# A change to a kernel

A Trainium2 kernel in raw Bass for eight cores. Each change is traced through the code before it is run; then its result is given, and at the end why.

## The inputs

From the reference program:

~~~python
kernel_name = 'mk_seq_preln_d1_jaxref_1024_325dd4'
def setup_inputs(seed: int = 0):
    np.random.seed(seed)
    _w = jnp.asarray
    def _L0_attn_setup():
        import jax, jax.numpy as jnp
        import numpy as np
        DIM = 1024
        HEADS = 16
        GROUPS = 4
        DIM_HEAD = 64
        INNER = HEADS * DIM_HEAD
        KV_DIM = 2 * DIM_HEAD * GROUPS
        B, N = (4, 2048)
        EPS = 1e-06
        def _layernorm(x, scale, bias, eps=EPS):
            mu = jnp.mean(x, axis=-1, keepdims=True)
            var = jnp.mean(jnp.square(x - mu), axis=-1, keepdims=True)
            return (x - mu) * jax.lax.rsqrt(var + eps) * scale + bias
        key = jax.random.key(seed)
        ks = jax.random.split(key, 10)
        lecun = lambda k, shape: jax.random.normal(k, shape, jnp.float32) * (1.0 / np.sqrt(shape[0]))
        return {'x': jax.random.normal(ks[0], (B, N, DIM), jnp.float32), 'ln_scale': jnp.ones((DIM,), jnp.float32), 'ln_bias': jnp.zeros((DIM,), jnp.float32), 'Wq': lecun(ks[1], (DIM, INNER)), 'Wkv': lecun(ks[2], (DIM, KV_DIM)), 'qn_scale': jnp.ones((DIM_HEAD,), jnp.float32), 'qn_bias': jnp.zeros((DIM_HEAD,), jnp.float32), 'kn_scale': jnp.ones((DIM_HEAD,), jnp.float32), 'kn_bias': jnp.zeros((DIM_HEAD,), jnp.float32), 'Wout': lecun(ks[3], (INNER, DIM))}
    _L0_attn_in = _L0_attn_setup()
    def _L0_ffn_setup():
        import jax, jax.numpy as jnp
        import numpy as np
        EMBED_DIM = 1024
        HIDDEN = 4 * EMBED_DIM
        BATCH, SEQ = (4, 4096)
        EPS = 1e-05
        def _quant_weight(w):
            s = jnp.clip(jnp.mean(jnp.abs(w)), EPS, None)
            wq = jnp.clip(jnp.round(w / s), -1.0, 1.0) * s
            return w + jax.lax.stop_gradient(wq - w)
        def _quant_act(x):
            scale = 127.0 / jnp.clip(jnp.max(jnp.abs(x), axis=-1, keepdims=True), EPS, None)
            xq = jnp.clip(jnp.round(x * scale), -128.0, 127.0) / scale
            return x + jax.lax.stop_gradient(xq - x)
        def _bitlinear(x, w):
            return jnp.einsum('bsi,oi->bso', _quant_act(x), _quant_weight(w))
        key = jax.random.key(seed)
        k1, k2, k3 = jax.random.split(key, 3)
        x = jax.random.normal(k1, (BATCH, SEQ, EMBED_DIM), dtype=jnp.float32)
        w1 = jax.random.normal(k2, (HIDDEN, EMBED_DIM), dtype=jnp.float32) * (1.0 / np.sqrt(EMBED_DIM))
        w2 = jax.random.normal(k3, (EMBED_DIM, HIDDEN), dtype=jnp.float32) * (1.0 / np.sqrt(HIDDEN))
        return {'x': x, 'w1': w1, 'w2': w2}
    _L0_ffn_in = _L0_ffn_setup()
    _d = {
        "L0_attn_x": _L0_attn_in["x"],
        "L0_attn_ln_scale": _L0_attn_in["ln_scale"],
        "L0_attn_ln_bias": _L0_attn_in["ln_bias"],
        "L0_attn_Wq": _L0_attn_in["Wq"],
        "L0_attn_Wkv": _L0_attn_in["Wkv"],
        "L0_attn_qn_scale": _L0_attn_in["qn_scale"],
        "L0_attn_qn_bias": _L0_attn_in["qn_bias"],
        "L0_attn_kn_scale": _L0_attn_in["kn_scale"],
        "L0_attn_kn_bias": _L0_attn_in["kn_bias"],
        "L0_attn_Wout": _L0_attn_in["Wout"],
        "L0_ffn_w1": _L0_ffn_in["w1"],
        "L0_ffn_w2": _L0_ffn_in["w2"],
    }
    _x0 = _d["L0_attn_x"]
    _d["L0_attn_x"] = jax.random.normal(jax.random.fold_in(jax.random.key(seed), 1), (16, 2048, 1024), dtype=_x0.dtype)
    del _x0
    return _d
~~~

## The kernel

This version passes the check below. Parts that the changes do not touch are left out, as marked.

~~~python
import numpy as np
import ml_dtypes
from contextlib import ExitStack
import concourse.bass as bass
import concourse.mybir as mybir
from concourse.bass_utils import run_bass_kernel_spmd
from concourse.alu_op_type import AluOpType as OP
F32 = mybir.dt.float32
BF16 = mybir.dt.bfloat16
F16 = mybir.dt.float16
F8 = mybir.dt.float8e4
AF = mybir.ActivationFunctionType
AX = mybir.AxisListType
NSEQ, N, D, NH, NG, DH, HID = 2, 2048, 1024, 16, 4, 64, 4096
NT = NSEQ * N // 128
NB = NSEQ * N // 512
RND = 1536.0
TABLES = "natural_log_exp_and_others"
SLOTS = {"SG": 6, "SH": 4, "LK": 8, "LX": 4, "LAO": 2, "OUT": 4}
DMA = ("CONST", "SG", "SH", "LK", "LX", "LAO", "AOS", "OUT", "SPL", "LXT", "WRO", "WRQ", "WQS", "WOS")
TILES = {1: (0, 2), 2: (2, 6), 3: (6, 10), 4: (10, 14), 5: (14, 18), 6: (18, 22), 7: (22, 26), 8: (26, 32)}
STAGE = {2: 3, 3: 7, 4: 11, 5: 15, 6: 19}
FIRST = 36
PE_JOBS = ("XT", "KV", "KT", "Q", "QT", "AT", "WO", "YT", "F1", "HT", "F2", "WS")
class Plan:
    def __init__(self):
        self.order = {e: [] for e in ("pe", "act", "dve", "pool", "sp")}
        self.count = {}
        self.value = {}
        self.bank = {}
        self.due = []
        self.now = 0
    def put(self, engine, kind, *ix):
        name = kind + (str(ix[-1] % SLOTS[kind]) if kind in SLOTS else "")
        self.count[name] = self.count.get(name, 0) + 1
        self.value[(kind, *ix)] = (name, self.count[name] * (16 if kind in DMA else 1))
        self.order[engine].append((kind, *ix))
        if kind in PE_JOBS:
            self.bank[(kind, *ix)] = len(self.bank)
    def at(self, delay, engine, kind, *ix):
        self.due.append((self.now + delay, engine, kind, *ix))
    def flush(self, until=None):
        left = []
        for k, (when, *job) in enumerate(self.due):
            if until is not None and tuple(until) in self.value:
                left = left + self.due[k:]
                break
            if when <= self.now or until is not None:
                self.put(*job)
            else:
                left.append((when, *job))
        self.due = left
    def need(self, *job):
        if job not in self.value:
            self.flush(until=job)
        assert job in self.value, job
def make_plan():
    pl = Plan()
    put, at = pl.put, pl.at
    def x_in(b):
        for T in range(4 * b, 4 * b + 4):
            put("sp", "LK", T)
            put("dve", "BN", T)
        put("act", "RX", b)
        if b < 4:
            put("dve", "NM", b)
    def x_norm(b):
        for T in range(4 * b, 4 * b + 4):
            put("act" if b < 4 else "dve", "XN", T)
    def xt(b, j):
        put("pe", "XT", b, j)
        put("act" if b < 4 else "dve", "XTE", b, j)
        if j == 3 and b > 0:
            put("sp", "SPL", b)
    def kv(T):
        put("pe", "KV", T)
        put("act", "KVE", T)
        put("pool", "KSQ", T)
        put("dve", "KRD", T)
        if T % 4 == 3:
            put("act", "RK", T // 4)
            for t in range(T - 3, T + 1):
                put("pool", "KN", t)
    def kt(b):
        put("pe", "KT", b)
        put("dve", "KTE", b)
    def q(T, h):
        if T >= 2:
            pl.need("QN", T - 2)
        put("pe", "Q", T, h)
        put("dve", "QE", T, h)
        if h == 1:
            put("pool", "QSQ", T)
            at(1, "dve", "QRD", T)
            at(1, "act", "RQ", T)
            at(2, "dve", "QN", T)
    def qt(T):
        pl.need("QN", T)
        put("pe", "QT", T)
        put("dve", "QTE", T)
    def lao(T):
        put("sp", "LAO", T)
    def at_(T):
        put("pe", "AT", T)
        put("dve", "ATE", T)
    def wo(T, h):
        pl.need("LX", T)
        if T and h == 0:
            pl.need("YQ", T - 1)
        put("pe", "WO", T, h)
        put("dve", "WOE", T, h)
        if h == 1:
            put("dve", "BN3", T)
            at(1, "act", "R3", T)
            at(1, "dve", "YQ", T)
    def yt(T):
        pl.need("YQ", T)
        put("pe", "YT", T)
        put("dve", "YTE", T)
    def f1(T, n):
        if T and n == 0:
            pl.need("HQ", T - 1)
        put("pe", "F1", T, n)
        put("dve", "F1E", T, n)
        if n == 7:
            at(1, "act", "GEL", T)
            at(2, "dve", "HQ", T)
    def ht(T, j):
        pl.need("HQ", T)
        put("pe", "HT", T, j)
        put("dve", "HTE", T, j)
    def f2(T, h, k):
        if k == 0:
            put("pe", "F2", T, h)
        else:
            pl.order["pe"].append(("F2+", T, h, k))
        if k == 3:
            put("dve", "F2E", T, h)
            if h == 1:
                put("sp", "OUT", T)
                if T + 4 < NT:
                    at(1, "sp", "LX", T + 4)
    def F1(T):
        return [(2.0, f1, T, n) for n in range(8)]
    def F2(T):
        return [(2.0, f2, T, h, k) for h in (0, 1) for k in range(4)]
    def HT(T):
        return [(0.6, ht, T, j) for j in range(4)]
    def Q(T):
        return [(2.0, q, T, h) for h in (0, 1)]
    def WO(T):
        return [(2.0, wo, T, h) for h in (0, 1)]
    def sg_user(i):
        if i < 2:
            return ("dve", "WKC", i)
        if i < 6:
            return ("pool", "WQC", i - 2)
        if i < 10:
            return ("act", "WOC", i - 6)
        if i < 42:
            return ("act" if i % 2 else "dve", "WA" if i % 2 else "WD", (i - 10) // 16, (i - 10) % 16)
        return ("dve", "WT", 0, i - 42)
    def weights(i):
        if i < 58:
            job = sg_user(i)
            if job[1] == "WQC":
                put("dve", "WQM", job[2])
            put(*job)
            if job[1] == "WQC" and job[2] == 3:
                put("sp", "WQS", 0)
            if job[1] == "WOC" and job[2] == 3:
                put("sp", "WOS", 0)
            if i in (25, 41):
                put("pe", "WS", job[2])
                put("dve", "WSE", job[2])
        else:
            put("dve", "WT", 1, i - 58)
        if 2 <= i < 54:
            put("sp", "SG", i + 4)
        if 55 <= i < 71:
            put("sp", "SH", i - 55)
    put("sp", "CONST", 0)
    put("pool", "ONES", 0)
    put("dve", "BND", 0)
    put("act", "BNA", 0)
    put("dve", "BNE", 0)
    x_in(0)
    put("sp", "SG", 0)
    put("sp", "SG", 1)
    x_norm(0)
    weights(0)
    weights(1)
    x_in(1)
    for i in range(2, 6):
        put("sp", "SG", i)
    for b in range(4):
        for j in range(4):
            xt(b, j)
        if b < 3:
            x_norm(b + 1)
            x_in(b + 2)
        for T in range(4 * b, 4 * b + 4):
            kv(T)
        weights(2 + b)
        kt(b)
    for T in range(4):
        for h in (0, 1):
            q(T, h)
        if T > 1:
            qt(T - 2)
        for i in range(3):
            weights(6 + 3 * T + i)
    qt(2)
    qt(3)
    stream = 18
    for p in range(NB + 1):
        jobs = []
        if p == 0:
            for b in range(4, 8):
                jobs += [(0.0, x_norm, b)]
                if b < 7:
                    jobs += [(0.0, x_in, b + 1)]
                jobs += [(0.6, xt, b, j) for j in range(4)]
                jobs += [(2.0, kv, T) for T in range(4 * b, 4 * b + 4)]
                jobs += [(0.6, kt, b)]
        A = 4 * (p + 1)
        if p < 2:
            jobs += [(0.0, put, "sp", "LXT", p + 1)]
            jobs += Q(A) + Q(A + 1) + [(0.6, qt, A)] + Q(A + 2) + [(0.6, qt, A + 1)] + Q(A + 3)
            jobs += [(0.6, qt, A + 2), (0.6, qt, A + 3)]
            if p == 1:
                jobs += [(0.0, put, "sp", "WRO", 1), (0.0, lao, 0), (0.0, lao, 1)]
                jobs += [(0.0, put, "sp", "LX", t) for t in range(4)]
                jobs += [(0.0, None)]
        if p:
            for T in range(*TILES[p]):
                if T == 0:
                    jobs += [(0.6, at_, 0)] + WO(0)
# ... lines 239 to 305 left out
    def __init__(self, q, plan, sems):
        self.q, self.plan, self.sems, self.passed = q, plan, sems, {}
    def wait_ge(self, *job):
        name, value = self.plan.value[job]
        if self.passed.get(name, 0) < value:
            self.q.wait_ge(self.sems[name], value)
            self.passed[name] = value
def build_program(detect_races=True):
# ... lines 314 to 317 left out
    x_in = nc.dram_tensor("x", [NSEQ * N, D], F32, kind="ExternalInput").ap()
    wq_in = nc.dram_tensor("wq", [D, D], F32, kind="ExternalInput").ap()
    wkv_in = nc.dram_tensor("wkv", [D, 512], F32, kind="ExternalInput").ap()
    wout_in = nc.dram_tensor("wout", [D, D], F32, kind="ExternalInput").ap()
    w1t_in = nc.dram_tensor("w1t", [D, HID], F32, kind="ExternalInput").ap()
    w2t_in = nc.dram_tensor("w2t", [HID, D], F32, kind="ExternalInput").ap()
    ln2_in = nc.dram_tensor("ln2", [128, 16], F32, kind="ExternalInput").ap()
    qkn_in = nc.dram_tensor("qkn", [128, 4], F32, kind="ExternalInput").ap()
    qkr_in = nc.dram_tensor("qkr", [128, 256], F32, kind="ExternalInput").ap()
    idb_in = nc.dram_tensor("idb", [128, 128], BF16, kind="ExternalInput").ap()
    idh_in = nc.dram_tensor("idh", [128, 128], F16, kind="ExternalInput").ap()
    ones_in = nc.dram_tensor("ones", [128, 128], F32, kind="ExternalInput").ap()
    y_out = nc.dram_tensor("y", [NSEQ * N, D], F32, kind="ExternalOutput").ap()
    scr_x = nc.dram_tensor("scr_x", [NB, 128, 4096], BF16).ap()
    scr_ao = nc.dram_tensor("scr_ao", [NB, 128, 4096], BF16).ap()
    scr_wq = nc.dram_tensor("scr_wq", [128, 8192], BF16).ap()
    scr_wo = nc.dram_tensor("scr_wo", [128, 8192], BF16).ap()
    def sb(name, width, dt):
        return es.enter_context(nc.sbuf_tensor(name, [128, width], dt))[:]
    W1f = sb("W1", 8 * HID, F8)
    W1 = W1f.rearrange("p (c w) -> p c w", w=HID)
    WOB = W1f.bitcast(BF16)[:, 8192:16384]
    W2f = sb("W2", 32 * D, F8)
    W2 = W2f.rearrange("p (c w) -> p c w", w=D)
    WR = sb("WR", 8192, BF16)
    WRc = WR.rearrange("p (c w) -> p c w", w=D)
    K = sb("K", 2 * 2 * N, BF16).rearrange("p (s g n) -> p s g n", s=2, g=2)
    V = sb("V", 2 * 4 * 16 * 65, BF16).rearrange("p (s g k d) -> p s g k d", s=2, g=4, k=16)
    QB = [sb(f"QB{i}", 4096, BF16) for i in range(2)]
    QBc = [a.rearrange("p (c w) -> p c w", w=512) for a in QB]
    WKV = QBc[1]
    P = sb("P", 4 * 1024, BF16).rearrange("p (k w) -> p k w", w=1024)
    AOf = sb("AO", 4 * 1024, BF16)
    AO = AOf.rearrange("p (t w) -> p t w", w=1024)
    XS = sb("XS", 2 * 1024, F32).rearrange("p (k w) -> p k w", w=1024)
    XSb = XS.rearrange("p k w -> p (k w)").bitcast(BF16)
    AOL = XSb[:, 0:2048].rearrange("p (k w) -> p k w", w=1024)
    AOT = XSb[:, 2048:4096].rearrange("p (k c w) -> p k c w", k=2, c=8)
    XQ = sb("XQ", 1024, F32)
    X2 = sb("X2", 4 * 1024, F32).rearrange("p (k w) -> p k w", w=1024)
    XC = sb("XC", 1024, F32)
    YB = sb("YB", 1024, F32)
    YQ = YB.bitcast(F16)[:, 0:1024]
    YT = YB.bitcast(BF16)[:, 1024:2048].rearrange("p (c w) -> p c w", w=128)
    KR = YB.rearrange("p (k w) -> p k w", w=256)
    KS = XC.rearrange("p (k w) -> p k w", w=256)
    H = sb("H", HID, F32)
    HQ = sb("HQ", HID, F16)
    XN = HQ.bitcast(BF16).rearrange("p (t w) -> p t w", w=1024)
    HT = sb("HT", HID, BF16)
    HTc = HT.rearrange("p (c w) -> p c w", w=128)
    HTx = HT.rearrange("p (c w) -> p c w", w=512)
    SG = [W2f.bitcast(F32)[:, 2048 * k:2048 * k + 2048] for k in range(4)] + \
        [H[:, 2048 * k:2048 * k + 2048] for k in range(2)]
    SH = [SG[4], SG[5], HQ.bitcast(F32), HT.bitcast(F32)]
    XK = [X2[:, k] for k in range(4)] + [W1f.bitcast(F32)[:, 1024 * k:1024 * k + 1024] for k in range(4)]
    QH = sb("QH", 2 * 1024, BF16).rearrange("p (k w) -> p k w", w=1024)
    KH = QH[:, 0].rearrange("p (t w) -> p t w", w=256)
    idb = sb("c_idb", 128, BF16)
    idh = sb("c_idh", 128, F16)
    ones = sb("c_ones", 128, F32)
# ... lines 379 to 382 left out
    def col(name, width):
        cols[name] = sb("s_" + name, width, F32)
        return cols[name]
# ... lines 386 to 409 left out
    PS = es.enter_context(nc.psum_tensor("PS", [128, 2 * 1024], F32))[:].rearrange("p (k w) -> p k w", w=1024)
    PV = es.enter_context(nc.psum_tensor("PV", [128, 1024], F32))[:]
    PA = es.enter_context(nc.psum_tensor("PA", [128, 1024], F32))[:]
    PVr = PV.rearrange("p (r w) -> p r w", w=512)
    def bank(dt, *job):
        k = pl.bank[job] % 2
        return PA[:, 512 * k:512 * k + 512] if dt == F32 else \
            PA.bitcast(dt)[:, 1024 * k:1024 * k + 1024]
    CONSUMER = {"XT": "XTE", "KV": "KVE", "KT": "KTE", "Q": "QE", "QT": "QTE", "AT": "ATE", "WO": "WOE",
                "YT": "YTE", "F1": "F1E", "HT": "HTE", "F2": "F2E", "WS": "WSE"}
    by_bank = {n: job for job, n in pl.bank.items()}
    sems = {name: es.enter_context(nc.semaphore("m_" + name)) for name in pl.count}
    vseq = es.enter_context(nc.semaphore("vseq"))
    aseq = es.enter_context(nc.semaphore("aseq"))
    blk = es.enter_context(nc.Block())
    def stages(T):
        return max([2] + [p + 1 for p in STAGE if STAGE[p] + 2 <= T])
    @blk.sync
    def _(q):
        sp = Queue(q, pl, sems)
        for kind, *ix in pl.order["sp"]:
            if kind == "CONST":
                for dst, src in ((idb, idb_in), (idh, idh_in), (ones, ones_in), (ln2, ln2_in),
                                 (qkn, qkn_in), (qkr, qkr_in)):
                    q.dma_start(out=dst, in_=src).then_inc(sems["CONST"], 16)
            elif kind == "SG":
                i, = ix
# ... lines 437 to 443 left out
                elif 16 <= i < 48:
                    sp.wait_ge("WA" if i % 2 else "WD", (i - 16) // 16, (i - 16) % 16)
                elif i >= 48:
                    sp.wait_ge("WT", 0, i - 48)
                if i < 2:
                    q.dma_start(out=slot.rearrange("p (c w) -> p c w", w=512),
                                in_=wkv_in[512 * i:512 * i + 512].rearrange("(c p) w -> p c w", p=128)
                                ).then_inc(sems[f"SG{i % 6}"], 16)
                elif i < 10 or 26 <= i < 42:
                    w_in, r = (wq_in, i - 2) if i < 6 else (wout_in, i - 6) if i < 10 else (w2t_in, i - 26)
                    q.dma_start(out=slot.rearrange("p (c w) -> p c w", w=1024),
                                in_=w_in[256 * r:256 * r + 256].rearrange("(c p) w -> p c w", p=128)
                                ).then_inc(sems[f"SG{i % 6}"], 16)
                else:
                    r = (i - 10) % 16
                    q.dma_start(out=slot, in_=w1t_in[128 * (r // 2):128 * (r // 2) + 128,
                                                     2048 * (r % 2):2048 * (r % 2) + 2048]
                                ).then_inc(sems[f"SG{i % 6}"], 16)
            elif kind == "SH":
                r, = ix
# ... lines 464 to 467 left out
                elif r == 2:
                    sp.wait_ge("XT", 7, 3)
                else:
                    sp.wait_ge("SPL", 7)
                    sp.wait_ge("KV", 31)
                q.dma_start(out=SH[r % 4].rearrange("p (c w) -> p c w", w=1024),
                            in_=w2t_in[256 * r:256 * r + 256].rearrange("(c p) w -> p c w", p=128)
                            ).then_inc(sems[f"SH{r % 4}"], 16)
            elif kind == "LK":
                T, = ix
                if T >= 8:
                    sp.wait_ge("XN", T - 8)
                q.dma_start(out=XK[T % 8], in_=x_in[128 * T:128 * T + 128]).then_inc(sems[f"LK{T % 8}"], 16)
            elif kind == "LX":
                T, = ix
                if T >= 4:
                    sp.wait_ge("OUT", T - 4)
                else:
                    sp.wait_ge("XN", 31)
                q.dma_start(out=X2[:, T % 4], in_=x_in[128 * T:128 * T + 128]).then_inc(sems[f"LX{T % 4}"], 16)
            elif kind == "AOS":
                p, = ix
                sp.wait_ge("NRM", 8 * p + 7)
                q.dma_start(out=scr_ao[p], in_=AOf).then_inc(sems["AOS"], 16)
            elif kind == "LAO":
                T, = ix
                sp.wait_ge("AOS", T // 4)
                sp.wait_ge("QN", 4 * stages(T) + 3)
                if T >= 2:
                    sp.wait_ge("AT", T - 2)
                q.dma_start(out=AOL[:, T % 2], in_=scr_ao[T // 4, :, 1024 * (T % 4):1024 * (T % 4) + 1024]
                            ).then_inc(sems[f"LAO{T % 2}"], 16)
            elif kind == "SPL":
                b, = ix
                sp.wait_ge("XTE", b, 3)
                q.dma_start(out=scr_x[b], in_=HT).then_inc(sems["SPL"], 16)
            elif kind == "LXT":
                b, = ix
                sp.wait_ge("SPL", b)
                if b == 1:
                    sp.wait_ge("KV", 31)
                else:
                    sp.wait_ge("S", 128 * (b - 1) - 1)
                q.dma_start(out=QB[b % 2], in_=scr_x[b]).then_inc(sems["LXT"], 16)
            elif kind == "WQS":
                sp.wait_ge("WQC", 3)
# ... lines 514 to 527 left out
            elif kind == "OUT":
                T, = ix
                sp.wait_ge("F2E", T, 1)
                q.dma_start(out=y_out[128 * T:128 * T + 128], in_=X2[:, T % 4]).then_inc(sems[f"OUT{T % 4}"], 16)
        for T in range(NT - 4, NT):
            sp.wait_ge("OUT", T)
    @blk.tensor
    def _(q):
        pe = Queue(q, pl, sems)
        def free(kind, *ix):
            n = pl.bank[(kind, *ix)]
            if n >= 2:
                was, *wix = by_bank[n - 2]
                pe.wait_ge(CONSUMER[was], *wix)
        q.wait_ge(sems["CONST"], 96)
        for kind, *ix in pl.order["pe"]:
            if kind == "S":
# ... lines 545 to 550 left out
                pe.wait_ge("QTE", 4 * p + 3)
                pe.wait_ge("KTE", 4 * s + kt // 4)
                for r in (0, 1):
                    ins = q.matmul(out=PS[:, i % 2, 512 * r:512 * r + 512],
                                   lhsT=K[64 * r:64 * r + 64, s, pr, 128 * kt:128 * kt + 128],
                                   rhs=QBc[p % 2][64 * r:64 * r + 64, c], start=True, stop=True)
                ins.then_inc(sems["S"], 1)
            elif kind == "PV":
# ... lines 559 to 562 left out
                pe.wait_ge("EXP", i)
                pe.wait_ge("KVE", 16 * s + kt)
                pe.wait_ge("ONES", 0)
                if kt == 0 and u:
                    pe.wait_ge("NRM", u - 1)
# ... lines 568 to 574 left out
            elif kind == "XT":
# ... lines 576 to 579 left out
                for c in (0, 1):
                    for t in range(4):
                        ins = q.transpose(out=o[:, 512 * c + 128 * t:512 * c + 128 * t + 128],
                                          in_=XN[:, t, 256 * j + 128 * c:256 * j + 128 * c + 128], identity=idb)
                ins.then_inc(sems["XT"], 1)
            elif kind == "KV":
                T, = ix
                b, t = divmod(T, 4)
                free("KV", T)
                pe.wait_ge("XTE", b, 3)
                pe.wait_ge("WKC", 1)
                o = bank(F32, "KV", T)
                xn = QBc[0] if b == 0 else HTx
                for c in range(8):
                    ins = q.matmul(out=o, lhsT=xn[:, c, 128 * t:128 * t + 128], rhs=WKV[:, c],
                                   start=(c == 0), stop=(c == 7))
                ins.then_inc(sems["KV"], 1)
            elif kind == "KT":
                b, = ix
                free("KT", b)
                pe.wait_ge("KN", 4 * b + 3)
                o = bank(BF16, "KT", b)
                for pr in (0, 1):
# ... lines 603 to 622 left out
                ins.then_inc(sems["Q"], 1)
            elif kind == "QT":
                T, = ix
                free("QT", T)
                pe.wait_ge("QN", T)
                o = bank(BF16, "QT", T)
                for c in range(8):
# ... lines 630 to 632 left out
            elif kind == "AT":
                T, = ix
# ... lines 635 to 651 left out
            elif kind == "YT":
                T, = ix
                free("YT", T)
                pe.wait_ge("YQ", T)
                o = bank(F16, "YT", T)
                for c in range(8):
# ... lines 658 to 670 left out
            elif kind == "HT":
# ... lines 672 to 675 left out
                for c in range(8):
                    ins = q.transpose(out=o[:, 128 * c:128 * c + 128],
                                      in_=HQ[:, 1024 * j + 128 * c:1024 * j + 128 * c + 128], identity=idh)
                ins.then_inc(sems["HT"], 1)
            elif kind in ("F2", "F2+"):
                T, h, k = (*ix, 0) if kind == "F2" else ix
# ... lines 682 to 698 left out
                         start=True, stop=True).then_inc(sems["WS"], 1)
    @blk.scalar
    def _(q):
        act = Queue(q, pl, sems)
        seq = [0]
        def then(ins):
            ins.then_inc(aseq, 1)
            seq[0] += 1
            q.wait_ge(aseq, seq[0])
        for kind, *ix in pl.order["act"]:
            if kind == "EXP":
                i, = ix
                act.wait_ge("S", i)
                if i >= 4:
                    act.wait_ge("PV", i - 4)
                act.wait_ge("BNE", 0)
                q.activation(out=P[:, i % 4], in_=PS[:, i % 2], func=AF.Exp, bias=nbnd[:, 0:1],
                             scale=0.125).then_inc(sems["EXP"], 1)
            elif kind == "GEL":
                T, = ix
                q.preload_act_table_set("gelu_and_others")
                act.wait_ge("F1E", T, 7)
                q.activation(out=H, in_=H, func=AF.Gelu).then_inc(sems["GEL"], 1)
                q.preload_act_table_set(TABLES)
            elif kind == "BNA":
                act.wait_ge("BND", 0)
# ... lines 725 to 734 left out
            elif kind == "XN":
                T, = ix
                b, t = divmod(T, 4)
                act.wait_ge("NM", b)
                if b:
                    act.wait_ge("XT", b - 1, 3)
                q.activation(out=XN[:, t], in_=XK[T % 8], func=AF.Identity, bias=nmx[:, T:T + 1],
                             scale=rx[:, T:T + 1]).then_inc(sems["XN"], 1)
            elif kind == "XTE":
                b, j = ix
                act.wait_ge("XT", b, j)
                if j == 0 and b >= 2:
                    act.wait_ge("SPL", b - 1)
                    act.wait_ge("KV", 4 * b - 1)
                o = bank(BF16, "XT", b, j)
                xn = QBc[0] if b == 0 else HTx
                for k in (0, 1):
                    c = 2 * j + k
                    ins = q.activation(out=xn[:, c], in_=o[:, 512 * k:512 * k + 512], func=AF.Identity,
                                       bias=ln2[:, 8 + c:9 + c], scale=ln2[:, c:c + 1])
                ins.then_inc(sems["XTE"], 1)
            elif kind == "KVE":
                T, = ix
                s, kt = divmod(T, 16)
                act.wait_ge("KV", T)
                if T >= 4:
                    act.wait_ge("KN", T - 4)
                act.wait_ge("ONES", 0)
                o = bank(F32, "KV", T)
                q.activation(out=V[:, s, :, kt, 0:64], in_=o[:, 256:512].rearrange("p (g d) -> p g d", d=64),
                             func=AF.Copy)
                q.activation(out=KR[:, T % 4], in_=o[:, 0:256], func=AF.Copy).then_inc(sems["KVE"], 1)
            elif kind == "RK":
                b, = ix
                act.wait_ge("KRD", 4 * b + 3)
                o = rk[:, 16 * (b % 2):16 * (b % 2) + 16]
                then(q.activation(out=o, in_=ssk[:, 16 * (b % 2):16 * (b % 2) + 16], func=AF.Ln,
                                  bias=cst[:, 1:2], scale=1.0 / 64))
                q.activation(out=o, in_=o, func=AF.Exp, scale=-0.5).then_inc(sems["RK"], 1)
            elif kind == "RQ":
                T, = ix
                act.wait_ge("QRD", T)
                o = rq[:, 16 * (T % 2):16 * (T % 2) + 16]
                then(q.activation(out=o, in_=ssq[:, 16 * (T % 2):16 * (T % 2) + 16], func=AF.Ln,
                                  bias=cst[:, 1:2], scale=1.0 / 64))
                q.activation(out=o, in_=o, func=AF.Exp, scale=-0.5).then_inc(sems["RQ"], 1)
            elif kind == "R3":
                T, = ix
                act.wait_ge("BN3", T)
                o = r3[:, T:T + 1]
                then(q.activation(out=o, in_=mv3[:, 2 * T + 1:2 * T + 2], func=AF.Ln, bias=cst[:, 2:3]))
                q.activation(out=o, in_=o, func=AF.Exp, scale=-0.5).then_inc(sems["R3"], 1)
            elif kind == "WOC":
                i, = ix
                act.wait_ge("SG", 6 + i)
                q.activation(out=WOB[:, 2048 * i:2048 * i + 2048], in_=SG[i],
                             func=AF.Copy).then_inc(sems["WOC"], 1)
            elif kind == "WA":
                m, r = ix
                act.wait_ge("SG", 10 + 16 * m + r)
                act.wait_ge("ONES", 0)
                w = SG[(10 + 16 * m + r) % 6]
                q.activation(out=w, in_=w, func=AF.Abs,
                             accum_out=wsum[:, 16 * m + r:16 * m + r + 1]).then_inc(sems["WA"], 1)
    @blk.gpsimd
    def _(q):
        pool = Queue(q, pl, sems)
        for kind, *ix in pl.order["pool"]:
            if kind == "ONES":
                q.memset(wsum, 0.0)
                for k, v in enumerate((1e-11, 1e-6, 1e-5)):
                    q.memset(cst[:, k:k + 1], v)
                q.memset(V.rearrange("p s g k d -> p (s g k) d")[:, :, 64:65], 1.0).then_inc(sems["ONES"], 1)
            elif kind == "WQC":
                i, = ix
                pool.wait_ge("WQM", i)
                q.tensor_tensor(out=WR[:, 2048 * i:2048 * i + 2048].rearrange("p (g d) -> p g d", d=64),
                                in0=SG[2 + i].rearrange("p (g d) -> p g d", d=64),
                                in1=gmean[:, 32 * i:32 * i + 32].unsqueeze(2).broadcast_to([128, 32, 64]),
                                op=OP.subtract).then_inc(sems["WQC"], 1)
            elif kind == "KSQ":
                T, = ix
                pool.wait_ge("KVE", T)
                if T >= 2:
                    pool.wait_ge("KRD", T - 2)
                q.tensor_tensor(out=KS[:, T % 2], in0=KR[:, T % 4], in1=KR[:, T % 4],
                                op=OP.mult).then_inc(sems["KSQ"], 1)
            elif kind == "KN":
                T, = ix
                b, t = divmod(T, 4)
                pool.wait_ge("RK", b)
                pool.wait_ge("KVE", T)
                if t == 0 and b:
                    pool.wait_ge("KT", b - 1)
                if t == 0 and b == 4:
                    pool.wait_ge("QT", 3)
                k = b % 2 * 16 + 4 * t
                q.tensor_tensor(out=KH[:, t].rearrange("p (g d) -> p g d", d=64),
                                in0=KR[:, T % 4].rearrange("p (g d) -> p g d", d=64),
                                in1=rk[:, k:k + 4].unsqueeze(2).broadcast_to([128, 4, 64]),
                                op=OP.mult).then_inc(sems["KN"], 1)
            elif kind == "QSQ":
                T, = ix
                pool.wait_ge("QE", T, 1)
                if T >= 1:
                    pool.wait_ge("QRD", T - 1)
                q.tensor_tensor(out=XQ, in0=XS[:, T % 2], in1=XS[:, T % 2],
                                op=OP.mult).then_inc(sems["QSQ"], 1)
    @blk.vector
    def _(q):
        dve = Queue(q, pl, sems)
        seq = [0]
        def then(ins):
            ins.then_inc(vseq, 1)
            seq[0] += 1
            q.wait_ge(vseq, seq[0])
        q.wait_ge(sems["CONST"], 96)
        for kind, *ix in pl.order["dve"]:
            if kind == "NRM":
                u, = ix
                p, c = divmod(u, 8)
                dve.wait_ge("PV", 16 * u + 15)
                if c == 0 and p:
                    dve.wait_ge("AOS", p - 1)
                if u >= 2:
                    dve.wait_ge("NRM", u - 2)
# ... lines 861 to 863 left out
                for r in (0, 1):
                    ins = q.tensor_tensor(out=AO[:, :, 128 * c + 64 * r:128 * c + 64 * r + 64],
                                          in0=acc[:, r, :, 0:64],
                                          in1=dn[:, r].unsqueeze(2).broadcast_to([128, 4, 64]), op=OP.mult)
                ins.then_inc(sems["NRM"], 1)
            elif kind == "BND":
                sq_, bq_, sk_, bk_ = (qkr[:, 64 * k:64 * k + 64] for k in range(4))
                g = gtmp.rearrange("p (k w) -> p k w", w=64)
                dve.wait_ge("ONES", 0)
                q.tensor_tensor(out=g[:, 0], in0=sq_, in1=sk_, op=OP.mult)
                q.tensor_tensor(out=g[:, 1], in0=sq_, in1=bk_, op=OP.mult)
                q.tensor_tensor(out=g[:, 2], in0=bq_, in1=sk_, op=OP.mult)
                then(q.tensor_tensor(out=g[:, 3], in0=bq_, in1=bk_, op=OP.mult))
                then(q.tensor_tensor(out=g[:, 1:3], in0=g[:, 1:3], in1=g[:, 1:3], op=OP.mult))
                q.tensor_reduce(out=gsum[:, 0:1], in_=g[:, 0], axis=AX.X, op=OP.max, apply_absolute_value=True)
                q.tensor_reduce(out=gsum[:, 3:4], in_=g[:, 3], axis=AX.X, op=OP.add, apply_absolute_value=True)
                q.tensor_reduce(out=gsum[:, 1:3], in_=g[:, 1:3], axis=AX.X, op=OP.add).then_inc(sems["BND"], 1)
            elif kind == "BNE":
                dve.wait_ge("BNA", 0)
# ... lines 883 to 889 left out
            elif kind == "BN":
                T, = ix
# ... lines 892 to 904 left out
            elif kind == "XN":
                T, = ix
                b, t = divmod(T, 4)
                dve.wait_ge("RX", b)
                dve.wait_ge("BN", T)
                if b:
                    dve.wait_ge("XT", b - 1, 3)
                q.tensor_scalar(out=XN[:, t], in0=XK[T % 8], scalar1=mvx[:, 2 * T:2 * T + 1],
                                scalar2=rx[:, T:T + 1], op0=OP.subtract, op1=OP.mult).then_inc(sems["XN"], 1)
            elif kind == "XTE":
                b, j = ix
                dve.wait_ge("XT", b, j)
                if j == 0 and b >= 2:
                    dve.wait_ge("SPL", b - 1)
                    dve.wait_ge("KV", 4 * b - 1)
                o = bank(BF16, "XT", b, j)
                xn = QBc[0] if b == 0 else HTx
                for k in (0, 1):
                    c = 2 * j + k
                    ins = q.tensor_scalar(out=xn[:, c], in0=o[:, 512 * k:512 * k + 512], scalar1=ln2[:, c:c + 1],
                                          scalar2=ln2[:, 8 + c:9 + c], op0=OP.mult, op1=OP.add)
                ins.then_inc(sems["XTE"], 1)
            elif kind == "KRD":
                T, = ix
                dve.wait_ge("KSQ", T)
                k = T // 4 % 2 * 16 + T % 4 * 4
                q.tensor_reduce(out=ssk[:, k:k + 4], in_=KS[:, T % 2].rearrange("p (g d) -> p g d", d=64),
                                axis=AX.X, op=OP.add).then_inc(sems["KRD"], 1)
            elif kind == "KTE":
                b, = ix
                dve.wait_ge("KT", b)
                s, k = divmod(b, 4)
                q.tensor_scalar(out=K[:, s, :, 512 * k:512 * k + 512],
                                in0=bank(BF16, "KT", b).rearrange("p (g n) -> p g n", g=2),
                                scalar1=qkn[:, 2:3], scalar2=qkn[:, 3:4], op0=OP.mult,
                                op1=OP.add).then_inc(sems["KTE"], 1)
            elif kind == "QE":
                T, h = ix
                dve.wait_ge("Q", T, h)
                if T >= 2:
                    dve.wait_ge("QN", T - 2)
                if T >= 12:
                    dve.wait_ge("WO", STAGE[T // 4 - 1] + 1, 1)
                q.tensor_copy(out=XS[:, T % 2, 512 * h:512 * h + 512],
                              in_=bank(F32, "Q", T, h)).then_inc(sems["QE"], 1)
            elif kind == "QRD":
                T, = ix
                dve.wait_ge("QSQ", T)
                q.tensor_reduce(out=ssq[:, 16 * (T % 2):16 * (T % 2) + 16],
                                in_=XQ.rearrange("p (g d) -> p g d", d=64),
                                axis=AX.X, op=OP.add).then_inc(sems["QRD"], 1)
            elif kind == "QN":
                T, = ix
                dve.wait_ge("RQ", T)
                if T >= 2:
                    dve.wait_ge("QT", T - 2)
                if T < 8:
                    dve.wait_ge("KT", 4 * (T // 4) + 3)
                q.tensor_tensor(out=QH[:, T % 2].rearrange("p (g d) -> p g d", d=64),
                                in0=XS[:, T % 2].rearrange("p (g d) -> p g d", d=64),
                                in1=rq[:, 16 * (T % 2):16 * (T % 2) + 16].unsqueeze(2).broadcast_to([128, 16, 64]),
                                op=OP.mult).then_inc(sems["QN"], 1)
            elif kind == "QTE":
                T, = ix
                p, t = divmod(T, 4)
                dve.wait_ge("QT", T)
                if p == 0 and t == 0:
                    dve.wait_ge("KV", 3)
                q.tensor_scalar(out=QBc[p % 2][:, :, 128 * t:128 * t + 128],
                                in0=bank(BF16, "QT", T).rearrange("p (c w) -> p c w", w=128),
                                scalar1=qkn[:, 0:1], scalar2=qkn[:, 1:2], op0=OP.mult,
                                op1=OP.add).then_inc(sems["QTE"], 1)
            elif kind == "ATE":
                T, = ix
                dve.wait_ge("AT", T)
                dve.wait_ge("QN", 4 * stages(T) + 3)
                if T >= 2:
                    dve.wait_ge("WO", T - 2, 1)
# ... lines 983 to 990 left out
            elif kind == "BN3":
                T, = ix
                dve.wait_ge("WOE", T, 1)
                if T >= 1:
                    dve.wait_ge("YQ", T - 1)
                q.bn_stats(out=bs3[:, 0:6], in_=X2[:, T % 4, 0:512])
                then(q.bn_stats(out=bs3[:, 6:12], in_=X2[:, T % 4, 512:1024]))
# ... lines 998 to 1002 left out
            elif kind == "YQ":
                T, = ix
                dve.wait_ge("R3", T)
                dve.wait_ge("BN3", T)
                dve.wait_ge("WSE", 0)
                dve.wait_ge("KN", 31)
                if T >= 1:
                    dve.wait_ge("YT", T - 1)
# ... lines 1011 to 1017 left out
                q.tensor_scalar(out=YQ, in0=XC, scalar1=tmp[:, 2:3], scalar2=RND, op0=OP.mult,
                                op1=OP.add).then_inc(sems["YQ"], 1)
            elif kind == "YTE":
                T, = ix
# ... lines 1022 to 1024 left out
                q.tensor_scalar(out=YT, in0=bank(F16, "YT", T).rearrange("p (c w) -> p c w", w=128), scalar1=-RND,
                                scalar2=None, op0=OP.add).then_inc(sems["YTE"], 1)
            elif kind == "F1E":
                T, n = ix
                dve.wait_ge("F1", T, n)
                dve.wait_ge("YQ", T)
                if T >= 1:
                    dve.wait_ge("HQ", T - 1)
                dve.wait_ge("WT", 1, 15)
                q.tensor_scalar(out=H[:, 512 * n:512 * n + 512], in0=bank(F32, "F1", T, n), scalar1=c1[:, T:T + 1],
                                scalar2=None, op0=OP.mult).then_inc(sems["F1E"], 1)
            elif kind == "HQ":
                T, = ix
# ... lines 1038 to 1059 left out
                q.tensor_scalar(out=HT[:, 1024 * j:1024 * j + 1024], in0=bank(F16, "HT", T, j), scalar1=-RND,
                                scalar2=None, op0=OP.add).then_inc(sems["HTE"], 1)
# ... lines 1062 to 1129 left out
def head_order():
    out = []
    for c in range(8):
        a = c if c < 4 else c + 4
        out += list(range(64 * a, 64 * a + 64)) + list(range(64 * a + 256, 64 * a + 320))
    return np.array(out)
def make_inmaps(L):
# ... lines 1137 to 1140 left out
    shared = dict(
# ... lines 1142 to 1149 left out
        qkn=np.ascontiguousarray(np.stack([np.tile(a, 2) for a in norms], axis=1)),
        qkr=np.ascontiguousarray(np.tile(np.concatenate(norms)[None], (128, 1))),
# ... lines 1152 to 1156 left out
    for core in range(8):
# ... lines 1158 to 1161 left out
def kernel(**inputs):
    nc = build_program()
    maps = make_inmaps(inputs)
    res = run_bass_kernel_spmd(nc, maps, core_ids=list(range(8)))
    out = np.empty((16, N, D), dtype=np.float32)
    for core in range(8):
        out[2 * core:2 * core + 2] = res.results[core]["y"].reshape(NSEQ, N, D)
    return out
~~~

## The check

Each version is built for the chip and then run in the instruction-level simulator with its race detector on. The run must end, and the outputs must be finite and agree with the reference within bounds. A version can fail by a data race, a semaphore race, a deadlock, NaN or inf, wrong values, a read of memory that it has not written, or a refusal by the build. The simulator fills memory that was never written with NaN and refuses most reads of bytes that still belong to an earlier tile.

## Change 1, to the kernel above

~~~diff
--- before.py
+++ after.py
@@ -70,17 +70,19 @@
     def xt(b, j):
         put("pe", "XT", b, j)
         put("act" if b < 4 else "dve", "XTE", b, j)
-        if j == 3 and b > 0:
-            put("sp", "SPL", b)
     def kv(T):
         put("pe", "KV", T)
         put("act", "KVE", T)
         put("pool", "KSQ", T)
-        put("dve", "KRD", T)
-        if T % 4 == 3:
-            put("act", "RK", T // 4)
-            for t in range(T - 3, T + 1):
-                put("pool", "KN", t)
+        if T % 4:
+            put("dve", "KRD", T - 1)
+    def k_hat(b):
+        if b > 0:
+            put("sp", "SPL", b)
+        put("dve", "KRD", 4 * b + 3)
+        put("act", "RK", b)
+        for T in range(4 * b, 4 * b + 4):
+            put("pool", "KN", T)
     def kt(b):
         put("pe", "KT", b)
         put("dve", "KTE", b)
@@ -91,9 +93,9 @@
         put("dve", "QE", T, h)
         if h == 1:
             put("pool", "QSQ", T)
-            at(1, "dve", "QRD", T)
-            at(1, "act", "RQ", T)
-            at(2, "dve", "QN", T)
+            at(2, "dve", "QRD", T)
+            at(3, "act", "RQ", T)
+            at(4, "dve", "QN", T)
     def qt(T):
         pl.need("QN", T)
         put("pe", "QT", T)
@@ -111,8 +113,8 @@
         put("dve", "WOE", T, h)
         if h == 1:
             put("dve", "BN3", T)
-            at(1, "act", "R3", T)
-            at(1, "dve", "YQ", T)
+            at(2, "act", "R3", T)
+            at(3, "dve", "YQ", T)
     def yt(T):
         pl.need("YQ", T)
         put("pe", "YT", T)
@@ -179,30 +181,35 @@
             put("sp", "SG", i + 4)
         if 55 <= i < 71:
             put("sp", "SH", i - 55)
+    put("pool", "ONES", 0)
+    x_in(0)
     put("sp", "CONST", 0)
-    put("pool", "ONES", 0)
+    put("sp", "SG", 0)
+    put("sp", "SG", 1)
+    x_norm(0)
     put("dve", "BND", 0)
     put("act", "BNA", 0)
     put("dve", "BNE", 0)
-    x_in(0)
-    put("sp", "SG", 0)
-    put("sp", "SG", 1)
-    x_norm(0)
     weights(0)
     weights(1)
     x_in(1)
     for i in range(2, 6):
         put("sp", "SG", i)
-    for b in range(4):
+    for b in range(5):
         for j in range(4):
-            xt(b, j)
+            if b < 4:
+                xt(b, j)
+            if j == 1 and b:
+                k_hat(b - 1)
         if b < 3:
             x_norm(b + 1)
             x_in(b + 2)
-        for T in range(4 * b, 4 * b + 4):
-            kv(T)
-        weights(2 + b)
-        kt(b)
+        if b:
+            kt(b - 1)
+        if b < 4:
+            for T in range(4 * b, 4 * b + 4):
+                kv(T)
+            weights(2 + b)
     for T in range(4):
         for h in (0, 1):
             q(T, h)
@@ -220,13 +227,18 @@
                 jobs += [(0.0, x_norm, b)]
                 if b < 7:
                     jobs += [(0.0, x_in, b + 1)]
-                jobs += [(0.6, xt, b, j) for j in range(4)]
+                jobs += [(0.6, xt, b, 0), (0.6, xt, b, 1)]
+                if b > 4:
+                    jobs += [(0.0, k_hat, b - 1)]
+                jobs += [(0.6, xt, b, 2), (0.6, xt, b, 3)]
+                if b > 4:
+                    jobs += [(0.6, kt, b - 1)]
                 jobs += [(2.0, kv, T) for T in range(4 * b, 4 * b + 4)]
-                jobs += [(0.6, kt, b)]
+            jobs += [(0.0, k_hat, 7)]
         A = 4 * (p + 1)
         if p < 2:
             jobs += [(0.0, put, "sp", "LXT", p + 1)]
-            jobs += Q(A) + Q(A + 1) + [(0.6, qt, A)] + Q(A + 2) + [(0.6, qt, A + 1)] + Q(A + 3)
+            jobs += Q(A) + [(0.6, kt, 7)] * (p == 0) + Q(A + 1) + [(0.6, qt, A)] + Q(A + 2) + [(0.6, qt, A + 1)] + Q(A + 3)
             jobs += [(0.6, qt, A + 2), (0.6, qt, A + 3)]
             if p == 1:
                 jobs += [(0.0, put, "sp", "WRO", 1), (0.0, lao, 0), (0.0, lao, 1)]
@@ -346,7 +358,8 @@
     QB = [sb(f"QB{i}", 4096, BF16) for i in range(2)]
     QBc = [a.rearrange("p (c w) -> p c w", w=512) for a in QB]
     WKV = QBc[1]
-    P = sb("P", 4 * 1024, BF16).rearrange("p (k w) -> p k w", w=1024)
+    Pf = sb("P", 4 * 1024, BF16)
+    P = Pf.rearrange("p (k w) -> p k w", w=1024)
     AOf = sb("AO", 4 * 1024, BF16)
     AO = AOf.rearrange("p (t w) -> p t w", w=1024)
     XS = sb("XS", 2 * 1024, F32).rearrange("p (k w) -> p k w", w=1024)
@@ -366,7 +379,7 @@
     XN = HQ.bitcast(BF16).rearrange("p (t w) -> p t w", w=1024)
     HT = sb("HT", HID, BF16)
     HTc = HT.rearrange("p (c w) -> p c w", w=128)
-    HTx = HT.rearrange("p (c w) -> p c w", w=512)
+    XT = [a.rearrange("p (c w) -> p c w", w=512) for a in (QB[0], HT, Pf, HT, XSb, HT, XSb, HT)]
     SG = [W2f.bitcast(F32)[:, 2048 * k:2048 * k + 2048] for k in range(4)] + \
         [H[:, 2048 * k:2048 * k + 2048] for k in range(2)]
     SH = [SG[4], SG[5], HQ.bitcast(F32), HT.bitcast(F32)]
@@ -500,7 +513,7 @@
             elif kind == "SPL":
                 b, = ix
                 sp.wait_ge("XTE", b, 3)
-                q.dma_start(out=scr_x[b], in_=HT).then_inc(sems["SPL"], 16)
+                q.dma_start(out=scr_x[b], in_=(None, HT, Pf, HT, XSb, HT, XSb, HT)[b]).then_inc(sems["SPL"], 16)
             elif kind == "LXT":
                 b, = ix
                 sp.wait_ge("SPL", b)
@@ -589,7 +602,7 @@
                 pe.wait_ge("XTE", b, 3)
                 pe.wait_ge("WKC", 1)
                 o = bank(F32, "KV", T)
-                xn = QBc[0] if b == 0 else HTx
+                xn = XT[b]
                 for c in range(8):
                     ins = q.matmul(out=o, lhsT=xn[:, c, 128 * t:128 * t + 128], rhs=WKV[:, c],
                                    start=(c == 0), stop=(c == 7))
@@ -705,6 +718,8 @@
             ins.then_inc(aseq, 1)
             seq[0] += 1
             q.wait_ge(aseq, seq[0])
+        q.preload_act_table_set(TABLES)
+        act.wait_ge("ONES", 0)
         for kind, *ix in pl.order["act"]:
             if kind == "EXP":
                 i, = ix
@@ -712,6 +727,8 @@
                 if i >= 4:
                     act.wait_ge("PV", i - 4)
                 act.wait_ge("BNE", 0)
+                act.wait_ge("SPL", 2)
+                act.wait_ge("KV", 11)
                 q.activation(out=P[:, i % 4], in_=PS[:, i % 2], func=AF.Exp, bias=nbnd[:, 0:1],
                              scale=0.125).then_inc(sems["EXP"], 1)
             elif kind == "GEL":
@@ -743,11 +760,11 @@
             elif kind == "XTE":
                 b, j = ix
                 act.wait_ge("XT", b, j)
-                if j == 0 and b >= 2:
-                    act.wait_ge("SPL", b - 1)
-                    act.wait_ge("KV", 4 * b - 1)
+                if j == 0 and b == 3:
+                    act.wait_ge("SPL", 1)
+                    act.wait_ge("KV", 7)
                 o = bank(BF16, "XT", b, j)
-                xn = QBc[0] if b == 0 else HTx
+                xn = XT[b]
                 for k in (0, 1):
                     c = 2 * j + k
                     ins = q.activation(out=xn[:, c], in_=o[:, 512 * k:512 * k + 512], func=AF.Identity,
@@ -848,7 +865,6 @@
             ins.then_inc(vseq, 1)
             seq[0] += 1
             q.wait_ge(vseq, seq[0])
-        q.wait_ge(sems["CONST"], 96)
         for kind, *ix in pl.order["dve"]:
             if kind == "NRM":
                 u, = ix
@@ -870,6 +886,7 @@
                 sq_, bq_, sk_, bk_ = (qkr[:, 64 * k:64 * k + 64] for k in range(4))
                 g = gtmp.rearrange("p (k w) -> p k w", w=64)
                 dve.wait_ge("ONES", 0)
+                q.wait_ge(sems["CONST"], 96)
                 q.tensor_tensor(out=g[:, 0], in0=sq_, in1=sk_, op=OP.mult)
                 q.tensor_tensor(out=g[:, 1], in0=sq_, in1=bk_, op=OP.mult)
                 q.tensor_tensor(out=g[:, 2], in0=bq_, in1=sk_, op=OP.mult)
@@ -914,11 +931,13 @@
             elif kind == "XTE":
                 b, j = ix
                 dve.wait_ge("XT", b, j)
-                if j == 0 and b >= 2:
-                    dve.wait_ge("SPL", b - 1)
-                    dve.wait_ge("KV", 4 * b - 1)
+                if j == 0 and b == 4:
+                    dve.wait_ge("QN", 3)
+                elif j == 0:
+                    dve.wait_ge("SPL", b - 2)
+                    dve.wait_ge("KV", 4 * b - 5)
                 o = bank(BF16, "XT", b, j)
-                xn = QBc[0] if b == 0 else HTx
+                xn = XT[b]
                 for k in (0, 1):
                     c = 2 * j + k
                     ins = q.tensor_scalar(out=xn[:, c], in0=o[:, 512 * k:512 * k + 512], scalar1=ln2[:, c:c + 1],
@@ -943,6 +962,9 @@
                 dve.wait_ge("Q", T, h)
                 if T >= 2:
                     dve.wait_ge("QN", T - 2)
+                if T >= 4:
+                    dve.wait_ge("SPL", 6)
+                    dve.wait_ge("KV", 27)
                 if T >= 12:
                     dve.wait_ge("WO", STAGE[T // 4 - 1] + 1, 1)
                 q.tensor_copy(out=XS[:, T % 2, 512 * h:512 * h + 512],
~~~

### Trace

1. The diff, in order.
 - `xt` loses `SPL`; the new `k_hat(b)` puts `SPL`, the last `KRD`, `RK` and four `KN`; `kv` puts `KRD` one tile late.
 - The delays of QRD/RQ/QN become 2/3/4 and those of R3/YQ become 2/3.
 - Prologue: `x_in(0)` and `x_norm(0)` move ahead of BND, and CONST is issued after the first LKs.
 - The block loop runs to 5, with `k_hat(b-1)` after `xt(b,1)` and `kt(b-1)` before the KVs of block b. The stage-0 jobs do likewise, and `kt(7)` follows `Q(4)`.
 - `XT[b]` replaces QB[0]/HTx: QB0, HT, Pf, HT, XSb, HT, XSb, HT. SPL's source and KV's `xn` follow it.
 - ACT gains a table preload and an ONES wait. EXP gains waits on SPL 2 and KV 11. ACT's XTE waits on SPL 1 and KV 7, at b=3 only.
 - DVE's CONST wait moves into BND. DVE's XTE waits on QN 3 (b=4), else on SPL b-2 and KV 4b-5. QE from T=4 waits on SPL 6 and KV 27.

2. Does DVE or ACT read constants too early? BND now holds `q.wait_ge(sems["CONST"], 96)`; the XTE readers of `ln2` wait on XT, and the PE queue passed CONST 96 before any transpose. ACT's users of `cst` sit behind its new ONES wait. The bodies of BN and NM are partly left out; printed parts show no constant there. CONST's six DMAs are awaited only as the full 96, so that sum is unambiguous.

3. Does the late KRD stall KS or KR? KS has two slots, and KSQ T waits on KRD T-2. KSQ 4 needs KRD 2, put by `kv(3)`. KSQ 5 needs KRD 3, put by `k_hat(0)` ahead of `kv(4)`. KVE 4 needs KN 0, whose RK 0 is earlier on ACT. Last trip: `kv(31)` puts KRD 30 and `k_hat(7)` puts KRD 31, RK 7 and KN 28..31. No cycle appears.

4. Does the later QN deadlock? `qt(T)` calls `pl.need("QN", T)`, which flushes the due list in order; per T the list holds QRD, RQ, QN. QN 4 waits on KT 7; `kt(7)` is on PE right after `Q(4)`, and its bank needs at most the consumers of Q(4), which precede QN 4 on DVE. QN 0..3 wait on KT 3, put at b=4 of the block loop. KN 16 waits on QT 3, which precedes stage 0. These orders close.

5. Who owns the new XT buffers?
 - Pf: block 2 writes it, KV 8..11 and SPL 2 read it, and EXP then waits on SPL 2 and KV 11.
 - XSb (the XS bytes): Q tiles 0..3 are done before XTE(4,0) by QN 3, since QN 3 comes after RQ 3, QRD 3 and QSQ 3, and QN 2 precedes it on the counter. XTE(6,0) waits on SPL 4 and KV 19, and QE(4) on SPL 6 and KV 27.
 - HT: XTE(3), XTE(5), XTE(7) wait on SPL 1, 3, 5 and KV 7, 15, 23.
 Each reuse has a wait of the right number. What remains is whether each SPL value really stands for its DMA.

6. Values of SPL. `SLOTS` has no SPL entry, so one semaphore counts all seven DMAs: SPL 1..7 give 16, 32, ..., 112. Before the change `XTE(b,0)` waited on SPL b-1 for b≥2, and SPL b waited on XTE(b,3), so at most one SPL was in flight. The removed lines carried that serialization. With alternating buffers, can two be in flight now?

7. First trip, SPL 1 and SPL 2. SP issues SPL 1 after `sp.wait_ge("XTE", 1, 3)`, value 8. XTE(2,0..3) go into Pf, and ACT's added wait is only under `j == 0 and b == 3`, so they do not wait for SPL 1. SPL 2 is issued after XTE(2,3), value 12. Between the two on SP stand LK 16..19, which wait on XN 8..11, and SG 8. XN 8..11 follow XT(1,3) and NM 2; no printed wait there reaches SPL 1. The SG guard lines are partly left out, but slot 2's previous user is WQC 0, a pool job that does not depend on SPL. So SPL 1 and SPL 2 can be outstanding together.

8. The wait that sees it. ACT's XTE(3,0) waits for SPL ≥ 16, meant as "SPL 1 has read all of HT". At that point ACT has already done XTE(2,3), which is exactly what lets SP issue SPL 2. Nothing makes SPL 2 start after this wait. Is order on the SP queue enough? The Trainium skill's page on DMA says completion is not FIFO per issuing engine, that each participating SDMA engine adds its own +1, and that two in-flight DMAs sharing a semaphore can fill each other's count. So 16 could be, for instance, 12 increments from SPL 1 and 4 from SPL 2, and XTE(3,0) would then overwrite HT while SPL 1 still reads it, unless another wait ahead of it already covers SPL 1. Without such a wait this one is ambiguous.

9. Middle and last trips. Does a later block restore the serialization?
 - SPL 3 is put by `k_hat(3)` and needs XTE(3,3), which needs SPL 1 but not SPL 2. EXP's wait for 32 could meet increments of SPL 3, unless a wait ahead of it already covers SPL 2.
 - XTE(4,0) waits on QN 3 and names no SPL; XTE(5,0) then waits for 48, and SPL 4 may by then be on the counter as well.
 - XTE(7,0) waits on SPL 5 (80) while SPL 6, allowed by XTE(6,3), may be running.
 - QE(4) waits for 96 with SPL 7 already issued.
 The final waits for SPL 7 are for the total, 112, and are sound.

10. Could KV waits order the DMAs by accident? KV 7 shows that PE has read HT; it says nothing about the DMA's read of it. KV waits on XTE and WKC, not on SPL. The elapsed time between block 1 and block 2 may let SPL 1 finish in practice, but duration is not an ordering edge.

11. Remaining places. `preload_act_table_set(TABLES)` comes before ACT's jobs and touches no tile. R3/YQ keep the order R3 then YQ, and `yt` and `wo` call `need` on YQ. XTE's new destinations are BF16 SBUF views of 4096 elements, the width of HT: Pf is 4·1024 BF16, and XSb is 2·1024 F32 seen as 4096 BF16. SBUF does not grow, since Pf only renames P.

12. Weighing. Job order, buffer sizes and reuse targets hold. The suspected fault is the shared SPL count: at XTE(3,0), a wait for 16 that increments of SPL 1 and SPL 2 could both meet if no other wait covers SPL 1, with similar waits in later blocks. It would be a structural ambiguity independent of values; the HT overwrite behind it would be a consequence on some schedules. The forecast is a semaphore race, with some room for a detector that treats one queue's DMAs as finishing in order.

Verdict before the run: it fails with a semaphore race (chance of passing: 23 in 100).

### Result

The version passed the check. It also gave the right result on a Trainium2 chip.

## Why change 1 passed

A near version failed with a data race:

~~~text
RaceCondition: Single-core race (core 0)
READ(s_cst) without proper synchronization with prior op WRITE(s_cst) which is Pool instruction #6, but this READ is only synchronized with Pool instructions through #4.
Prior Instruction I-24017 :  PL Memset out=[dt.float32@s_cst_set:[[3, 128], [1, 1]]] mode=Const constant=758115327 
Current Instruction I-20259 : ACT Activation out=[dt.float32@s_rx_set:[[32, 128], [1, 4]]] in=[dt.float32@s_mvx_set+1:[[64, 128], [2, 4]], dt.float32@s_cst_set:[[3, 128], [1, 1]], 1.000001, 0] func=ActivationFunctionType.Ln  update:S[aseq]++1
~~~

From that version to this one:

~~~diff
--- before.py
+++ after.py
@@ -719,4 +719,6 @@
             seq[0] += 1
             q.wait_ge(aseq, seq[0])
+        q.preload_act_table_set(TABLES)
+        act.wait_ge("ONES", 0)
         for kind, *ix in pl.order["act"]:
             if kind == "EXP":
@@ -864,5 +866,4 @@
             seq[0] += 1
             q.wait_ge(vseq, seq[0])
-        q.wait_ge(sems["CONST"], 96)
         for kind, *ix in pl.order["dve"]:
             if kind == "NRM":
@@ -886,4 +887,5 @@
                 g = gtmp.rearrange("p (k w) -> p k w", w=64)
                 dve.wait_ge("ONES", 0)
+                q.wait_ge(sems["CONST"], 96)
                 q.tensor_tensor(out=g[:, 0], in0=sq_, in1=sk_, op=OP.mult)
                 q.tensor_tensor(out=g[:, 1], in0=sq_, in1=bk_, op=OP.mult)
~~~

The place most easily broken is ACT's first read of `cst`. In the old prologue `BNA` came before `x_in(0)`. Its `act.wait_ge("BND", 0)` followed BND's `dve.wait_ge("ONES", 0)`, so every later ACT job stood behind Pool's memsets. The change puts `x_in(0)`, and with it `RX` 0, ahead of `BND` and `BNA`; that indirect edge then comes too late. The line that keeps it right is `act.wait_ge("ONES", 0)` before the ACT loop: ONES is incremented after the `cst` memsets, by the last memset.

The near version lacks that line. Its message names the pair: Pool's Memset I-24017 of `s_cst`, and ACT's Ln I-20259, which writes `s_rx` from `s_mvx` with `s_cst` as bias. It reports the read as synchronized only through Pool instruction #4, while the write is #6. The rule is from the skill pages: engines run independently and order each other only by semaphores. The preload in the same hunk orders nothing with Pool.

Moving the CONST wait into BND lets DVE begin block 0 early; BND's `qkr` reads still follow it, and `XTE` follows PE's own CONST wait.

The trace in hindsight. Steps 7 to 9 led the forecast wrong. What they say of the printed code holds, `then_inc(sems["SPL"], 16)` is one counter, and XTE(3,0)'s `act.wait_ge("SPL", 1)` can stand while SPL 2 is already issued; but they miss that `RX` 4, ahead of XTE(3,0) on ACT, waits on BN 19 and so on LK 19, which SP issues after SPL 1. The skill page on DMA says such a shared count can be met by a later DMA's increments. Step 12 took it, with some room left, that the detector would report by the page's rule; on this version it did not. The chip run was right once, which does not show the overlap cannot happen; no run with a forced overlap is shown.

Step 2 reached the decisive line but closed it in half a sentence, without noting that `RX` 0 now precedes `BNA`, whose wait on BND used to carry ONES.

Step 9 leaves out `LXT`, which asks for SPL 1 and 2 after all seven SPL jobs are on the SP queue; whether SP's wait on SPL 7 for `SH` stands ahead of it, which would drop the smaller wait, is not printed.

To carry over. When a prologue is reordered, check for each engine whether the first job now in front reads constants that another engine writes, and whether it had been covered only through a job that has moved behind it. Treat a partial wait on a shared DMA counter, with a later DMA on it possibly in flight, as a chip hazard by the skill page, unless another wait, such as one for a DMA issued later on the same queue and engines, already covers the DMA that is meant.
